# A change to a kernel

A Trainium2 kernel in raw Bass. Each change is traced through the code before it is run; then its result is given, and at the end why.

## The inputs

The reference program's inputs, by name, type and shape:

~~~text
x: float32 [4, 256, 128]
ctx_1024: float32 [4, 512, 128]
mask_BxS2_bk0: bool [4, 512]
mask_BxSxS2_bk1: bool [4, 256, 512]
L0_xattn_Wq: float32 [128, 128]
L0_xattn_bq: float32 [128]
L0_xattn_Wkv: float32 [256, 128]
L0_xattn_bkv: float32 [256]
L0_xattn_qn_w: float32 [8]
L0_xattn_qn_b: float32 [8]
L0_xattn_kn_w: float32 [8]
L0_xattn_kn_b: float32 [8]
L0_xattn_Wo: float32 [128, 128]
L0_xattn_bo: float32 [128]
L0_ffn_Wq: float32 [128, 128]
L0_ffn_bq: float32 [128]
L0_ffn_Wk: float32 [128, 128]
L0_ffn_bk: float32 [128]
L0_ffn_Wv: float32 [128, 128]
L0_ffn_bv: float32 [128]
L0_ffn_Wo: float32 [128, 128]
L0_ffn_bo: float32 [128]
L0_ffn_gW: float32 [128, 8]
L0_ffn_gb: float32 [8]
L0_ffn_W1: float32 [8, 128, 256]
L0_ffn_b1: float32 [8, 256]
L0_ffn_W2: float32 [8, 256, 128]
L0_ffn_b2: float32 [8, 128]
L0_ffn_ln1_g: float32 [128]
L0_ffn_ln1_b: float32 [128]
L0_ffn_ln2_g: float32 [128]
L0_ffn_ln2_b: float32 [128]
L1_xattn_Wq: float32 [128, 16, 8]
L1_xattn_bq: float32 [16, 8]
L1_xattn_Wk: float32 [128, 16, 8]
L1_xattn_bk: float32 [16, 8]
L1_xattn_Wv: float32 [128, 16, 8]
L1_xattn_bv: float32 [16, 8]
L1_xattn_Wo: float32 [16, 8, 128]
L1_xattn_bo: float32 [128]
L1_ffn_w_router: float32 [128, 8]
L1_ffn_b_router: float32 [8]
L1_ffn_w1: float32 [8, 128, 512]
L1_ffn_b1: float32 [8, 512]
L1_ffn_w2: float32 [8, 512, 128]
L1_ffn_b2: float32 [8, 128]
~~~

## The kernel

This version passes the check below. Parts that the changes do not touch are left out, as marked.

~~~python
import concourse.bass as bass
from concourse import mybir
from contextlib import ExitStack
F32 = mybir.dt.float32
BF16 = mybir.dt.bfloat16
U8 = mybir.dt.uint8
U32 = mybir.dt.uint32
ALU = mybir.AluOpType
ACT = mybir.ActivationFunctionType
AX = mybir.AxisListType
P = 128
B, SQ, SK, D = 4, 256, 512, 128
H, DH = 16, 8
TOK = B * SQ
NT = TOK // P
HU = 4
UPB = H // HU
UNITS = B * UPB
LEAD = 3
QT = SQ // P
E = 8
# ... lines 22 to 28 stand in the diff
MASKED = -(2.0 ** 99)
LOWEST = -3.0e38
ONES_PAIR = 1.0019378662109375
MINUS_ONES_PAIR = -1.0058441162109375
ISQ = DH ** -0.5
class Phase:
    def __init__(self, name, nk, sem, qk_norm, mask):
        self.name, self.nk, self.qk_norm, self.mask = name, nk, qk_norm, mask
        self.kw = nk * P
        kc = B * self.kw // CH
        jobs = []
        for c in range(kc):
            jobs.append(("k", c))
            if c < TOK // CH:
                jobs.append(("q", c))
        self.jobs = jobs
        self.vt = B * nk
        s = lambda what: sem(f"{name}_{what}")
        self.w_loaded = s("w_loaded")
        self.proj_ready = s("proj_ready")
        self.u_ready = qk_norm and s("u_ready")
        self.cent_ready = qk_norm and s("cent_ready")
        self.sq_ready = qk_norm and s("sq_ready")
        self.var_ready = qk_norm and s("var_ready")
        self.sd_ready = qk_norm and s("sd_ready")
        self.full_ready = s("full_ready")
        self.hi_ready = s("hi_ready")
        self.rest_ready = s("rest_ready")
# ... lines 57 to 63 stand in the diff
        self.v_masked = mask == "key" and s("v_masked")
        self.vcur_ready = s("vcur_ready")
        self.mcur_ready = mask == "full" and s("mcur_ready")
        self.max_ps = s("max_ps")
        self.max_done = s("max_done")
        self.max_half = mask == "full" and s("max_half")
        self.max_col = mask == "full" and s("max_col")
        self.max_row = s("max_row")
        self.max_placed = [s(f"max_placed{r}") for r in range(2)]
        self.st_ps = s("st_ps")
        self.exp_done = s("exp_done")
        self.pv_done = s("pv_done")
        self.o_ready = s("o_ready")
        self.ot_ps = s("ot_ps")
        self.rd_ready = s("rd_ready")
        self.norm_done = s("norm_done")
        self.att_ps = s("att_ps")
        self.att_ready = s("att_ready")
        self.out_ps = s("out_ps")
        self.out_done = s("out_done")
def batches(a, j):
    kind, c = a.jobs[j]
# ... lines 86 to 95 stand in the diff
        self.sd_ready = sem("norm_sd_ready")
        self.done = sem("norm_done")
        self.t_ps = sem("norm_t_ps")
        self.t_ready = sem("norm_t_ready")
class Norm:
    def __init__(self, i, halves_before, tiles_before, shared):
        self.i, self.half0, self.tile0 = i, halves_before, tiles_before
        self.var_ready, self.sd_ready, self.done = shared.var_ready, shared.sd_ready, shared.done
        self.t_ps, self.t_ready = shared.t_ps, shared.t_ready
class GateSemaphores:
    def __init__(self, sem):
        self.logit_ps = sem("gate_logit_ps")
        self.shifted = sem("gate_shifted")
        self.gate_exp = sem("gate_exp")
        self.weight_ready = sem("gate_weight_ready")
        self.wt_ps = sem("gate_wt_ps")
        self.wt_ready = sem("gate_wt_ready")
        self.b2_ps = sem("gate_b2_ps")
        self.acc_ready = sem("gate_acc_ready")
class Moe:
    def __init__(self, i, ft, sem, gates, act, topk):
        self.i, self.ft, self.act, self.topk, self.gates = i, ft, act, topk, gates
        s = lambda what: sem(f"moe{i}_{what}")
        self.small_loaded = s("small_loaded")
# ... lines 120 to 124 left out
def build(nc, I, out):
    ctx = ExitStack()
    with ctx:
        sb = lambda name, shape, dt=F32: ctx.enter_context(nc.sbuf_tensor(name, shape, dt))
        sem = lambda name: ctx.enter_context(nc.semaphore(name))
        PS = ctx.enter_context(nc.psum_tensor("PS", [P, 8, CH], F32))
        Kop = sb("Kop", [P, B * H, SK], BF16)
        Qop = sb("Qop", [P, B * H, SQ], BF16)
        Kself = Kop[:].rearrange("p a (c k) -> p (a c) k", k=SQ)[:, 0:B * H, :]
        scratch = sb("scratch", [P, 16 * CH])
        X = sb("X", [P, NT, D])
        XN = sb("XN", [P, NT, D])
        XB = sb("XB", [P, NT, D])
        xT = sb("xT", [P, TOK])
        ctxT = sb("ctxT", [P, B * SK])
        att = sb("att", [P, B, QT, D])
        parts = sb("parts", [P, 2, 3, CH], BF16)
        Vall = sb("Vall", [P, B * H, 4, DH + 1])
        Vcur = sb("Vcur", [P, 2, 4, HU, VW])
        mqk = sb("mqk", [P, B * QT, SK], BF16)
        mkq = sb("mkq", [P, B * 2, 2 * SQ], BF16)
        osb = sb("osb", [P, 2, SQ])
        mcur = sb("mcur", [P, 2, QT, SK], BF16)
        junk = parts[:].rearrange("p r s c -> p (r s) c")
# ... lines 149 to 152 left out
        ident = sb("ident", [P, P])
        identb = sb("identb", [P, P], BF16)
        cmat = sb("cmat", [P, P])
        gmat = sb("gmat", [P, P])
        iota = sb("iota", [P, E])
        keep = sb("keep", [P, B * 4])
        keepraw = sb("keepraw", [P, B * 4], U8)
# ... lines 160 to 173 left out
        mraw = att[:].rearrange("p b q c -> p (b q c)").bitcast(U8).rearrange("p (b k) -> p b k", k=SK)
        zrow = wT[0:1, :].bitcast(BF16)
        W = {}
        for p in "012":
            for n in "qkvo":
# ... lines 179 to 181 left out
            for n in "vo":
                W["b" + n + p] = sb(f"b{n}{p}", [P, D])
        lnw = sb("lnw", [P, 4])
        affine = [sb(f"affine{i}", [P, D]) for i in range(4)]
        gateW = [sb(f"gateW{i}", [P, E]) for i in range(2)]
        gateB = [sb(f"gateB{i}", [P, E]) for i in range(2)]
        b2s = [sb(f"b2s{i}", [E, D]) for i in range(2)]
        ubuf = scratch[:, 0:6 * CH].rearrange("p (j c) -> p j c", j=6)
        cbuf = scratch[:, 6 * CH:12 * CH].rearrange("p (j c) -> p j c", j=6)
        rbuf = scratch[:, 12 * CH:14 * CH].rearrange("p (j c) -> p j c", j=2)
        maskrow = scratch[0:1, 14 * CH:16 * CH].bitcast(BF16)
        maskrow_raw = scratch[0:1, 10 * CH:11 * CH].bitcast(U8)
        mkq_raw = scratch[:, 14 * CH:16 * CH].bitcast(U8).rearrange("p (b c) -> p b c", c=2 * SQ)
        prob = scratch[:].rearrange("p (r c) -> p r c", r=2)
        hid = scratch[:, 0:8 * CH].rearrange("p (r f c) -> p r f c", r=2, f=4)
# ... lines 197 to 203 stand in the diff
        maskrow_ready = sem("maskrow_ready")
        zerorow_ready = sem("zerorow_ready")
        mkq_ready = sem("mkq_ready")
        stored = sem("stored")
        dve_step = sem("dve_step")
        A = [Phase("ax", 4, sem, True, "key"), Phase("as", 2, sem, False, None),
             Phase("al", 4, sem, False, "full")]
        A[0].src = A[2].src = ctxT
        A[1].src = xT
        norms = NormSemaphores(sem)
        N = [Norm(i, 2 * (i - (i > 3)), NT * i + (i > 2), norms) for i in range(6)]
        gate_sems = GateSemaphores(sem)
        M = [Moe(0, 2, sem, gate_sems, ACT.Relu, 2), Moe(1, 4, sem, gate_sems, ACT.Gelu, 1)]
# ... lines 217 to 267 stand in the diff
            def place_max(a, u, par, half):
                sp.wait_ge(a.max_row, u + 1)
                for g in range(4):
# ... lines 271 to 288 stand in the diff
                    place_max(a, 2 * k, 0, k)
                    place_max(a, 2 * k + 1, 1, k)
            def experts(i, m):
                def load(e, slot, name):
                    w = m.ft * P
                    sp.dma_start(w1s[:, slot, 0:w + m.ft], I[f"w1{i}"][bass.ds(e, 1), :, :].rearrange("e p f -> p (e f)")).then_inc(m.w_loaded[slot], 16)
                    sp.dma_start(w2s[:, slot, 0:w], I[f"w2{i}"][bass.ds(e, 1), :, :].rearrange("e p f -> p (e f)")).then_inc(m.w_loaded[slot], 16)
                load(0, 0, "")
                load(1, 1, "")
                with sp.Fori(1, E // 2) as k:
                    sp.wait_ge(m.down_ps, (2 * k - 1) * NT)
# ... lines 300 to 313 stand in the diff
            sp.wait_ge(M[0].down_ps, E * NT)
            attention(A[2])
            sp.wait_ge(A[2].pv_done, UNITS)
            experts(1, M[1])
            sp.wait_ge(M[1].down_done, E * NT)
            sp.dma_start(out.rearrange("(t p) d -> p t d", p=P), XB[:]).then_inc(stored, 16)
            sp.wait_ge(stored, 16)
        @block.gpsimd
# ... lines 322 to 328 stand in the diff
            nc.gpsimd.memset(zrow, 0.0).then_inc(zerorow_ready, 1)
# ... lines 330 to 336 stand in the diff
                if not first:
                    pool.wait_ge(a.pv_done, u - 1)
                src = Vall[:, bass.ds(u * HU, HU), 0:a.nk, :].rearrange("p h k d -> p k h d")
                last = nc.gpsimd.tensor_copy(Vcur[:, par, 0:a.nk, :, 0:DH + 1], src)
                last.then_inc(a.vcur_ready, 1)
            def stage_mask(a, u, par, first=False):
                if a.mask == "full":
# ... lines 344 to 350 stand in the diff
                    for t in range(a.vt):
                        b, k = divmod(t, a.nk)
                        v = Vall[:, b * H:(b + 1) * H, k, :]
                        nc.gpsimd.tensor_scalar(v, v, keep[:, t:t + 1], None, ALU.mult).then_inc(a.v_masked, 1)
                    pool.wait_ge(a.v_masked, a.vt)
                else:
                    pool.wait_ge(a.v_ready, a.vt)
                stage_mask(a, 0, 0, True)
                stage_mask(a, 1, 1, True)
                stage(a, 0, 0, True)
                stage(a, 1, 1, True)
                stage_mask(a, 2, 0)
                stage_mask(a, 3, 1)
                stage_mask(a, 4, 0)
# ... lines 365 to 374 left out
                if a.mask == "key":
# ... lines 376 to 378 left out
        def _(act):
# ... lines 380 to 382 left out
            def norm_transposed(n):
                for half in range(2):
                    act.wait_ge(n.t_ps, n.half0 + half + 1)
                    nc.scalar.copy(xT[:, half * CH:(half + 1) * CH], PS[:, 6 + half, :]).then_inc(n.t_ready, 1)
            def prepare(a):
                nj = len(a.jobs)
# ... lines 389 to 397 left out
                for j in range(nj):
                    r = j % 2
                    act.wait_ge(a.full_ready, j + 1)
                    if j >= 2:
                        act.wait_ge(a.kept[r], kept_total(a, j - 2))
                    nc.scalar.copy(parts[:, r, 0, :], ubuf[:, j, :]).then_inc(a.hi_ready, 1)
                    act.wait_ge(a.rest_ready, j + 1)
                    nc.scalar.copy(parts[:, r, 1, :], rbuf[:, r, :]).then_inc(a.mid_ready, 1)
            def exps(a, u, par, first=False):
                if not first:
                    act.wait_ge(a.pv_done, u - 1)
                for s in range(2 * a.nk):
                    act.wait_ge(a.st_ps, u * 2 * a.nk + s + 1)
                    nc.scalar.activation(prob[:, par, s * CH:(s + 1) * CH], PS[:, 4 + s % 2, :],
                                         ACT.Exp).then_inc(a.exp_done, 1)
            def evacuate(a, u, par, first=False):
                act.wait_ge(a.pv_done, u + 1)
                if not first:
                    act.wait_ge(a.ot_ps, u - 1)
                nc.scalar.copy(osb[:, par, :], PS[:, 6, 0:SQ]).then_inc(a.o_ready, 1)
            def attention(i, a):
# ... lines 419 to 431 left out
                for half in range(2):
                    act.wait_ge(a.att_ps, half + 1)
                    nc.scalar.mul(xT[:, half * CH:(half + 1) * CH], PS[:, half, :],
# ... lines 435 to 440 left out
            def experts(i, m):
                def hidden(e, j, n0):
                    c = j % 2
                    if n0 is not None:
                        act.wait_ge(m.down_ps, n0)
                    for f in range(m.ft):
                        act.wait_ge(m.up_ps, (e * 2 + c) * m.ft + f + 1)
                        bank = (j * m.ft + f) % 4
                        nc.scalar.activation(hid[:, c, f, :], PS[:, bank, :], m.act,
                                             bias=w1s[:, j // 2, m.ft * P + f:m.ft * P + f + 1]).then_inc(m.hid_ready, 1)
                hidden(0, 0, None)
                hidden(0, 1, None)
                hidden(1, 2, 4)
                hidden(1, 3, 8)
# ... lines 455 to 461 stand in the diff
            prepare(A[0])
            attention(0, A[0])
            norm_sd(N[1])
            norm_transposed(N[1])
            prepare(A[1])
            attention(1, A[1])
            norm_sd(N[2])
            norm_transposed(N[2])
            gates(M[0])
            experts(0, M[0])
            norm_sd(N[3])
            norm_sd(N[4])
            norm_transposed(N[4])
            prepare(A[2])
            attention(2, A[2])
            norm_sd(N[5])
            norm_transposed(N[5])
            gates(M[1])
            experts(1, M[1])
        @block.vector
        def _(dve):
# ... lines 483 to 493 left out
            def over_tiles(t):
                return t[:].unsqueeze(1).to_broadcast([P, NT, D])
            def norm(n, src, dst, transposed=True):
                for t in range(NT):
                    count(V.bn_stats(stats[:, t, :], src[:, t, :]))
                sync()
                for t in range(NT):
                    count(V.bn_aggr(mv[:, t, :], stats[:, t, :]))
                sync()
                V.tensor_scalar(veps[:], mv[:, :, 1], 1e-5, None, ALU.add).then_inc(n.var_ready, 1)
                dve.wait_ge(n.sd_ready, n.i + 1)
                link(V.reciprocal(rs[:], sd[:]))
                for t in range(NT):
                    V.tensor_scalar(dst[:, t, :], src[:, t, :], mv[:, t, 0:1], rs[:, t:t + 1],
                                    ALU.subtract, ALU.mult).then_inc(n.done, 1)
                dve.wait_ge(n.done, n.tile0 + NT)
            def prepare(i, a):
                nj = len(a.jobs)
                dve.wait_ge(a.w_loaded, 16 * 8)
                for j, (kind, c) in enumerate(a.jobs):
                    dve.wait_ge(a.proj_ready, j + 1)
                    scale = ISQ if (kind == "q" and i == 1) else 1.0
                    ins = V.tensor_scalar(ubuf[:, j, :], PS[:, j, :], W[f"b{kind}{i}"][:], scale,
                                          ALU.add, ALU.mult)
                    ins.then_inc(a.u_ready if a.qk_norm else a.full_ready, 1)
                if a.qk_norm:
                    for j, (kind, c) in enumerate(a.jobs):
                        dve.wait_ge(a.sd_ready, j + 1)
                        link(V.reciprocal(ubuf[:, j, :], ubuf[:, j, :]))
                        link(V.tensor_tensor(cbuf[:, j, :], cbuf[:, j, :], ubuf[:, j, :], ALU.mult))
                        o = 0 if kind == "q" else 2
                        ins = V.tensor_scalar(ubuf[:, j, :], cbuf[:, j, :], lnw[:, o:o + 1],
                                              lnw[:, o + 1:o + 2], ALU.mult, ALU.add)
# ... lines 527 to 531 left out
            def split(a, j):
                r = j % 2
                dve.wait_ge(a.hi_ready, j + 1)
                V.tensor_tensor(rbuf[:, r, :], ubuf[:, j, :], parts[:, r, 0, :],
                                ALU.subtract).then_inc(a.rest_ready, 1)
                dve.wait_ge(a.mid_ready, j + 1)
                V.tensor_tensor(parts[:, r, 2, :], rbuf[:, r, :], parts[:, r, 1, :],
                                ALU.subtract).then_inc(a.parts_ready, 1)
            def values(i, a):
# ... lines 541 to 544 left out
                for t in range(a.vt):
                    b, k = divmod(t, a.nk)
                    if t % 4 == 0:
                        dve.wait_ge(a.v_ps, t // 4 + 1)
                    V.tensor_tensor(Vall[:, b * H:(b + 1) * H, k, 0:DH],
                                    PS[:, 6 + t // 4 % 2, t % 4 * D:(t % 4 + 1) * D].rearrange("p (h d) -> p h d", d=DH),
                                    W[f"bv{i}"][:].rearrange("p (h d) -> p h d", d=DH), ALU.add).then_inc(a.v_ready, 1)
            def maxima(a, u, par, first=False, finish=False):
                if not first:
                    dve.wait_ge(a.max_row, u - 1)
                if a.mask == "full":
                    dve.wait_ge(a.mcur_ready, u + 1)
                    dve.wait_ge(mqk_ready, 1)
                    for s in range(2 * a.nk):
                        if finish and s == a.nk:
                            normalise(a, u - LEAD - 2, 1 - par)
                        if s % 2 == 0:
                            dve.wait_ge(a.max_ps, u * 2 * a.nk + s + 2)
# ... lines 563 to 567 left out
                    dve.wait_ge(a.max_done, (u + 1) * a.nk)
                    V.tensor_copy(mst[:, par, 0:2 * a.nk], mstf[:, par, 0:2 * a.nk]).then_inc(a.max_col, 1)
                    dve.wait_ge(a.max_col, u + 1)
                else:
                    for p in range(a.nk):
                        if finish and p == a.nk // 2:
                            normalise(a, u - LEAD - 2, 1 - par)
                        dve.wait_ge(a.max_ps, u * 2 * a.nk + 2 * p + 2)
                        banks = PS[:, p % 2 * 2:p % 2 * 2 + 2, :]
                        if a.nk == 4:
                            V.tensor_reduce(mst[:, par, 2 * p:2 * p + 2], banks, AX.X, ALU.max).then_inc(a.max_done, 1)
                        else:
                            V.tensor_reduce(mst[:, par, 4 * p:4 * p + 4].rearrange("p (i q) -> p q i", q=2),
                                            banks.rearrange("p q (i k) -> p q i k", i=2), AX.X,
                                            ALU.max).then_inc(a.max_done, 1)
                    dve.wait_ge(a.max_done, (u + 1) * a.nk)
                if not first:
                    dve.wait_ge(a.max_placed[par], (u - par) * 32)
                V.transpose(mtr[:, par, :], mst[:, par, :]).then_inc(a.max_row, 1)
            def normalise(a, u, par, first=False):
                dve.wait_ge(a.ot_ps, u + 1)
                o = PS[:, 7, :].rearrange("p (r q h c) -> p r q h c", r=2, q=QT, h=HU)[:, 0]
                rd = rden[:, par, :].rearrange("p (q h) -> p q h", q=QT)
                V.reciprocal(rd, o[:, :, :, DH]).then_inc(a.rd_ready, 1)
                dve.wait_ge(a.rd_ready, u + 1)
                dst = att[:, bass.ds(u // UPB, 1), :, bass.ds(u % UPB * HU * DH, HU * DH)].rearrange(
                    "p b q (h d) -> p (b q) h d", h=HU)
                V.tensor_tensor(dst, o[:, :, :, 0:DH],
                                rd.unsqueeze(3).to_broadcast([P, QT, HU, DH]), ALU.mult).then_inc(a.norm_done, 1)
            def attention(i, a):
                maxima(a, 0, 0, True)
                maxima(a, 1, 1, True)
                maxima(a, 2, 0)
                maxima(a, 3, 1)
                maxima(a, 4, 0)
                if i == 0:
                    dve.wait_ge(mqk_ready, 1)
                maxima(a, 5, 1, finish=True)
                with dve.Fori(1, UNITS // 2 - 2) as k:
                    maxima(a, 2 * k + 4, 0, finish=True)
                    maxima(a, 2 * k + 5, 1, finish=True)
                for u in range(UNITS - LEAD - 2, UNITS):
                    normalise(a, u, u % 2)
            def project_out(i, a, res, dst):
                for t in range(NT):
                    dve.wait_ge(a.out_ps, t // 4 + 1)
                    V.tensor_tensor(dst[:, t, :], PS[:, 2 + t // 4, t % 4 * D:(t % 4 + 1) * D], res[:, t, :],
                                    ALU.add).then_inc(a.out_done, 1)
                dve.wait_ge(a.out_done, NT)
            def gates(i, m, res):
                g0, g1, g2, g3 = (g[:] for g in gl)
                dve.wait_ge(m.small_loaded, 16 * 3)
                dve.wait_ge(m.gates.logit_ps, m.i + 1)
                gb = gateB[i][:].unsqueeze(1).to_broadcast([P, NT, E])
                link(V.tensor_tensor(g2, PS[:, 0, 0:NT * E].rearrange("p (t e) -> p t e", e=E), gb, ALU.add))
                link(V.tensor_reduce(gs[:], g2, AX.X, ALU.max))
                per = gs[:].unsqueeze(2).to_broadcast([P, NT, E])
                V.tensor_tensor(g0, g2, per, ALU.subtract).then_inc(m.gates.shifted, 1)
                dve.wait_ge(m.gates.gate_exp, m.i + 1)
                link(V.tensor_reduce(gs[:], g1, AX.X, ALU.add))
                link(V.reciprocal(rs[:], gs[:]))
                link(V.tensor_tensor(g2, g1, rs[:].unsqueeze(2).to_broadcast([P, NT, E]), ALU.mult))
# ... lines 630 to 636 left out
                io = iota[:].unsqueeze(1).to_broadcast([P, NT, E])
                pick = lambda k: gif[:, :, k:k + 1].to_broadcast([P, NT, E])
                if m.topk == 1:
                    V.tensor_tensor(gw_[:], io, pick(0), ALU.is_equal).then_inc(m.gates.weight_ready, 1)
                else:
# ... lines 642 to 644 left out
                    V.tensor_tensor(gw_[:], g3, g2, ALU.mult).then_inc(m.gates.weight_ready, 1)
                dve.wait_ge(m.gates.weight_ready, m.i + 1)
                dve.wait_ge(m.gates.b2_ps, m.i + 1)
                V.tensor_tensor(XB[:], PS[:, 3:5, :].rearrange("p a (t d) -> p (a t) d", d=D), res[:],
                                ALU.add).then_inc(m.gates.acc_ready, 1)
                dve.wait_ge(m.gates.acc_ready, m.i + 1)
            def experts(i, m):
                def add(e, first=False):
                    for t in range(NT):
                        n = e * NT + t
                        dve.wait_ge(m.down_ps, n + 1)
                        if not first:
                            dve.wait_ge(m.down_done, n + 1 - NT)
                        V.scalar_tensor_tensor(XB[:, t, :], PS[:, 4 + t % 4, 0:D],
                                               gw_[:, t, bass.ds(e, 1)], XB[:, t, :],
                                               ALU.mult, ALU.add).then_inc(m.down_done, 1)
                add(0, True)
# ... lines 662 to 675 stand in the diff
            link(V.tensor_tensor(XB[:], X[:], over_tiles(W["bo0"]), ALU.add))
            attention(0, A[0])
            project_out(0, A[0], XB, X)
            norm(N[1], X, XN)
            dve.wait_ge(A[1].w_loaded, 16 * 8)
# ... lines 681 to 691 stand in the diff
            gates(0, M[0], XN)
            experts(0, M[0])
            norm(N[3], XB, XN)
            link(V.tensor_tensor(XN[:], XN[:], over_tiles(affine[2]), ALU.mult))
            link(V.tensor_tensor(XN[:], XN[:], over_tiles(affine[3]), ALU.add))
            link(V.tensor_tensor(X[:], X[:], XN[:], ALU.add))
            norm(N[4], X, XN)
            dve.wait_ge(A[2].w_loaded, 16 * 8)
            prepare(2, A[2])
            values(2, A[2])
            link(V.tensor_tensor(XB[:], X[:], over_tiles(W["bo2"]), ALU.add))
            attention(2, A[2])
            project_out(2, A[2], XB, X)
            norm(N[5], X, XN)
            gates(1, M[1], X)
            experts(1, M[1])
        @block.tensor
# ... lines 709 to 715 stand in the diff
                        pe.wait_ge(n.done, n.tile0 + NT + extra)
                    for t in range(4 * half, 4 * half + 4):
                        last = nc.tensor.transpose(PS[:, 6 + half, t % 4 * P:(t % 4 + 1) * P], XN[:, t, :], ident[:])
                    last.then_inc(n.t_ps, 1)
            def prepare(i, a, n):
                pe.wait_ge(a.w_loaded, 16 * 8)
                pe.wait_ge(ctx_loaded, 16)
                for j, (kind, c) in enumerate(a.jobs):
                    src = xT if kind == "q" else a.src
                    if j == 0 or src is xT:
                        pe.wait_ge(n.t_ready, n.half0 + 2)
                    mm(PS[:, j, :], W[f"{kind}{i}"][:], src[:, c * CH:(c + 1) * CH], start=True, stop=True).then_inc(a.proj_ready, 1)
                if a.qk_norm:
                    for j in range(len(a.jobs)):
                        pe.wait_ge(a.u_ready, j + 1)
                        mm(PS[:, j, :], cmat[:], ubuf[:, j, :], start=True, stop=True).then_inc(a.cent_ready, 1)
                    for j in range(len(a.jobs)):
                        pe.wait_ge(a.sq_ready, j + 1)
                        mm(PS[:, j, :], gmat[:], ubuf[:, j, :], start=True, stop=True).then_inc(a.var_ready, 1)
                for t in range(a.vt):
                    if t % 4 == 0 and t >= 8:
                        pe.wait_ge(a.v_ready, t - 4)
                    last = mm(PS[:, 6 + t // 4 % 2, t % 4 * D:(t % 4 + 1) * D], a.src[:, t * P:(t + 1) * P],
# ... lines 739 to 741 left out
            def max_slot(a, u, s, first=False):
                n = u * 2 * a.nk + s
                if s % 2 == 0 and not (first and s < 4):
                    pe.wait_ge(a.max_done, u * a.nk + s // 2 - 1)
                bank = s % 4
                hp, q = divmod(s, 2)
                if a.nk == 4:
                    last = mm(PS[:, bank, :], unit_head(Qop, u, hp, ROW_MAX, q * P, P),
                              unit_head(Kop, u, hp, ROW_MAX, 0, SK), start=True, stop=True)
                else:
                    for i in range(2):
                        last = mm(PS[:, bank, i * SQ:(i + 1) * SQ], unit_head(Qop, u, 2 * hp + i, ROW_MAX, q * P, P),
                                  unit_head(Kself, u, 2 * hp + i, ROW_MAX, 0, SQ), start=True, stop=True)
                last.then_inc(a.max_ps, 1)
            def unit_head(op, u, h, rows, first, n):
                return op[0:rows, bass.ds(u * HU + h, 1), first:first + n].rearrange("p o c -> p (o c)")
            def score_slot(a, u, s, first=False):
                n = u * 2 * a.nk + s
                if not (first and s < 2):
                    pe.wait_ge(a.exp_done, n - 1)
                bank = 4 + s % 2
                h, kt0 = divmod(2 * s, a.nk)
                K = Kop if a.nk == 4 else Kself
                if a.mask == "full":
                    mm(PS[:, bank, :], identb[:], mkq[:, bass.ds(u // UPB * 2 + s % 2, 1), :].rearrange("p o k -> p (o k)"),
                       start=True, stop=False, skip_group_check=True)
                for kk in range(2):
                    last = mm(PS[:, bank, kk * SQ:(kk + 1) * SQ],
                              unit_head(K, u, h, KROWS, (kt0 + kk) * P, P), unit_head(Qop, u, h, KROWS, 0, SQ),
                              start=a.mask != "full", stop=True, skip_group_check=True)
                last.then_inc(a.st_ps, 1)
            def value_tile(a, u, par, kt):
                for h in range(HU):
                    last = mm(PS[32 * h:32 * h + 32, 6, 0:SQ], Vcur[:, par, kt, h, :],
                              prob[:, par, (h * a.nk + kt) * SQ:(h * a.nk + kt + 1) * SQ],
                              start=kt == 0, stop=kt == a.nk - 1)
                if kt == a.nk - 1:
                    last.then_inc(a.pv_done, 1)
            def to_tokens(a, u, par, first=False):
                pe.wait_ge(a.o_ready, u + 1)
                if not first:
                    pe.wait_ge(a.norm_done, u)
                for q in range(QT):
                    last = nc.tensor.transpose(PS[:, 7, q * P:(q + 1) * P], osb[:, par, q * P:(q + 1) * P], ident[:])
                last.then_inc(a.ot_ps, 1)
            def step(a, u, par, half, maxes=True, scores=True, values=True, tokens=True, first=False, ftok=False):
                if scores:
                    pe.wait_ge(a.max_placed[par], half * 64 + 64)
                for i in range(a.nk):
                    if tokens and i == a.nk // 2:
                        to_tokens(a, u - 2, par, ftok)
                    for s in (2 * i, 2 * i + 1):
                        if maxes:
                            max_slot(a, u + LEAD, s)
                        if scores:
                            score_slot(a, u, s, first)
                    if values:
                        if i == 0:
                            pe.wait_ge(a.exp_done, u * 2 * a.nk)
                            pe.wait_ge(a.vcur_ready, u)
                            if not first_values(u):
                                pe.wait_ge(a.o_ready, u - 1)
                        value_tile(a, u - 1, 1 - par, i)
# ... lines 805 to 813 stand in the diff
                for u in range(LEAD):
                    for s in range(2 * a.nk):
                        max_slot(a, u, s, first=u == 0)
# ... lines 817 to 822 stand in the diff
                step(a, UNITS - 3, 1, UNITS // 2 - 2, maxes=False)
                step(a, UNITS - 2, 0, UNITS // 2 - 1, maxes=False)
                step(a, UNITS - 1, 1, UNITS // 2 - 1, maxes=False)
                step(a, UNITS, 0, 0, maxes=False, scores=False)
                to_tokens(a, UNITS - 1, 1)
                pe.wait_ge(a.norm_done, UNITS)
                for half in range(2):
                    for t in range(4 * half, 4 * half + 4):
                        last = nc.tensor.transpose(PS[:, half, t % 4 * P:(t % 4 + 1) * P], att[:, t // QT, t % QT, :], ident[:])
                    last.then_inc(a.att_ps, 1)
                for t in range(NT):
                    if t % 4 == 0:
                        pe.wait_ge(a.att_ready, t // 4 + 1)
                    last = mm(PS[:, 2 + t // 4, t % 4 * D:(t % 4 + 1) * D], xT[:, t * P:(t + 1) * P], W[f"o{i}"][:],
# ... lines 837 to 839 left out
            def gates(i, m, n):
                pe.wait_ge(m.small_loaded, 16 * 3)
                pe.wait_ge(n.t_ready, n.half0 + 2)
                for t in range(NT):
                    last = mm(PS[:, 0, t * E:(t + 1) * E], xT[:, t * P:(t + 1) * P], gateW[i][:], start=True, stop=True)
                last.then_inc(m.gates.logit_ps, 1)
                pe.wait_ge(m.gates.weight_ready, m.i + 1)
                for t in range(NT):
                    last = nc.tensor.transpose(PS[0:E, 1 + t // 4, t % 4 * P:(t % 4 + 1) * P], gw_[:, t, :], ident[:])
                last.then_inc(m.gates.wt_ps, 1)
                pe.wait_ge(m.gates.wt_ready, m.i + 1)
                for t in range(NT):
                    last = mm(PS[:, 3 + t // 4, t % 4 * D:(t % 4 + 1) * D], wT[:, t * P:(t + 1) * P], b2s[i][:], start=True, stop=True)
                last.then_inc(m.gates.b2_ps, 1)
                pe.wait_ge(m.gates.acc_ready, m.i + 1)
            def experts(i, m):
                def up(e, j, first=False):
# ... lines 857 to 859 left out
                    for f in range(m.ft):
                        n = (e * 2 + c) * m.ft + f
                        if not (first and c * m.ft + f < 4):
                            pe.wait_ge(m.hid_ready, n - 3)
                        mm(PS[:, (j * m.ft + f) % 4, :], w1s[:, j // 2, f * P:(f + 1) * P],
                           xT[:, c * CH:(c + 1) * CH], start=True, stop=True).then_inc(m.up_ps, 1)
                def down(e, j, first=False):
                    c = j % 2
                    pe.wait_ge(m.hid_ready, (e * 2 + c + 1) * m.ft)
                    for t in range(4):
                        n = e * NT + 4 * c + t
                        if not (first and c == 0):
# ... lines 872 to 893 left out
            norm_transpose(N[0])
            pe.wait_ge(identb_ready, 1)
            prepare(0, A[0], N[0])
            attention(0, A[0])
            norm_transpose(N[1])
            prepare(1, A[1], N[1])
            attention(1, A[1])
            norm_transpose(N[2], 1)
            gates(0, M[0], N[2])
            experts(0, M[0])
            norm_transpose(N[4])
            prepare(2, A[2], N[4])
            attention(2, A[2])
            norm_transpose(N[5])
            gates(1, M[1], N[5])
            experts(1, M[1])
def kernel(**inputs):
# ... lines 911 to 916 left out
    heads = lambda a: np.repeat(a, H)
    by_dim = lambda a: rows(a.reshape(-1, H, DH).transpose(0, 2, 1).reshape(-1, D))
    centre = np.kron(np.eye(DH) - np.full((DH, DH), 1.0 / DH), np.eye(H)).astype(np.float32)
    mean = np.kron(np.full((DH, DH), 1.0 / DH), np.eye(H)).astype(np.float32)
# ... lines 921 to 928 left out
    a = {
        "x": rows(g["x"].reshape(TOK, D)),
        "ctxT": rows(g["ctx_1024"].reshape(B * SK, D).T),
        "mask0_row": rows(m0.reshape(1, B * SK)),
        "mask0_col": rows(m0.reshape(B * SK // P, P).T),
        "mask1_qk": rows(m1.reshape(B * QT, P, SK).transpose(1, 0, 2)),
        "mask1_kq": rows(m1.reshape(B, SQ, SK // P, P).transpose(3, 0, 2, 1).reshape(P, B * 2, 2 * SQ)),
        "minus_ones": np.full((1, B * H * SK // 4), MINUS_ONES_PAIR, np.float32),
        "ident": np.eye(P, dtype=np.float32), "cmat": centre, "gmat": mean,
        "lnw": rows(np.stack([heads(g[x0 + n]) for n in ("qn_w", "qn_b", "kn_w", "kn_b")], 1)),
# ... lines 939 to 946 left out
        "gateW0": g[xf + "gW"], "gateB0": g[xf + "gb"], "b20": g[xf + "b2"],
        "w10": up(g[xf + "W1"], g[xf + "b1"], 2), "w20": down(g[xf + "W2"], 2),
        "gateW1": g[f1 + "w_router"], "gateB1": g[f1 + "b_router"], "b21": g[f1 + "b2"],
# ... lines 950 to 952 left out
    aps = {n: nc.dram_tensor("in_" + n, v.shape, mybir.dt.from_np(v.dtype), kind="ExternalInput").ap()
           for n, v in a.items()}
    out = nc.dram_tensor("out", (TOK, D), F32, kind="ExternalOutput").ap()
    build(nc, aps, out)
    r = run_bass_kernel_spmd(nc, [{"in_" + n: v for n, v in a.items()}], core_ids=[0])
    return r.results[0]["out"].reshape(B, SQ, D)
~~~

## The check

Each version is built for the chip and then run in the instruction-level simulator with its race detector on. The run must end, and the outputs must be finite and agree with the reference within bounds. A version can fail by a data race, a semaphore race, a deadlock, NaN or inf, wrong values, a read of memory that it has not written, or a refusal by the build. The simulator fills memory that was never written with NaN and refuses most reads of bytes that still belong to an earlier tile.

## Change 1, to the kernel above

~~~diff
--- before.py
+++ after.py
@@ -22,7 +22,7 @@
 CH = 512
 QPART = (0, 0, 0, 1, 1, 2)
 KPART = (0, 1, 2, 0, 1, 0)
-K_RUNS = ((0, 3), (3, 2), (5, 1))
+RUNS = ((0, 3), (3, 2), (5, 1))
 ROW_MASK, ROW_MAX = 64, 96
 KROWS = ROW_MAX + 1
 VW = 32
@@ -57,7 +57,8 @@
         self.mid_ready = s("mid_ready")
         self.parts_ready = s("parts_ready")
         self.kept = [s(f"kept{r}") for r in range(2)]
-        self.placed = s("placed")
+        self.placed = [s("placed_early"), s("placed_late")]
+        self.early = max(j for j, (kind, c) in enumerate(jobs) if c * CH < 2 * (self.kw if kind == "k" else SQ)) + 1
         self.maskrow_placed = mask != "full" and s("maskrow_placed")
         self.v_ps = s("v_ps")
         self.v_ready = s("v_ready")
@@ -86,10 +87,10 @@
     w = a.kw if kind == "k" else SQ
     return range(c * CH // w, (c + 1) * CH // w), w
 def kept_total(a, j):
-    return sum(16 * len(batches(a, i)[0]) for i in range(j % 2, j + 1, 2))
-def placed_total(a):
-    return sum(16 * len(batches(a, j)[0]) * len(K_RUNS if a.jobs[j][0] == "k" else QPART)
-               for j in range(len(a.jobs)))
+    return sum(16 * (1 if a.jobs[i][0] == "k" else len(RUNS)) for i in range(j % 2, j + 1, 2))
+def placed_total(a, late):
+    jobs = range(a.early, len(a.jobs)) if late else range(a.early)
+    return sum(16 * len(batches(a, j)[0]) * (len(RUNS) if a.jobs[j][0] == "k" else 1) for j in jobs)
 class NormSemaphores:
     def __init__(self, sem):
         self.var_ready = sem("norm_var_ready")
@@ -197,7 +198,8 @@
         w1s = scratch[:, 8 * CH:8 * CH + 2 * (CH + 4)].rearrange("p (r c) -> p r c", r=2)
         w2s = scratch[:, 11 * CH:13 * CH].rearrange("p (r c) -> p r c", r=2)
         x_loaded, ctx_loaded, const_loaded = sem("x_loaded"), sem("ctx_loaded"), sem("const_loaded")
-        masks_loaded = sem("masks_loaded")
+        masks_loaded, mask1_loaded = sem("masks_loaded"), sem("mask1_loaded")
+        affine_loaded = sem("affine_loaded")
         pool_rows = sem("pool_rows")
         pool_const = sem("pool_const")
         dve_const = sem("dve_const")
@@ -217,51 +219,51 @@
         identb_ready = sem("identb_ready")
         mqk_ready = sem("mqk_ready")
         bcast = lambda ap, n: ap.partition_broadcast(n)
-        kept_q = nc.dram_tensor("kept_q", (B, 3 * DH, H, SQ), BF16, kind="Internal").ap()
-        kept_k = {nk: nc.dram_tensor(f"kept_k{nk}", (B, 3 * DH, H, nk * P), BF16, kind="Internal").ap()
+        kept_q = nc.dram_tensor("kept_q", (len(QPART) * DH, H, B, SQ), BF16, kind="Internal").ap()
+        kept_k = {nk: nc.dram_tensor(f"kept_k{nk}", (3 * DH, H, B, nk * P), BF16, kind="Internal").ap()
                   for nk in (2, 4)}
         block = ctx.enter_context(nc.Block())
         @block.sync
         def _(sp):
             sp.dma_start(X[:], I["x"].rearrange("(t p) d -> p t d", p=P)).then_inc(x_loaded, 16)
-            sp.dma_start(maskrow_raw, I["mask0_row"]).then_inc(masks_loaded, 16)
-            sp.dma_start(keepraw[:], I["mask0_col"]).then_inc(masks_loaded, 16)
-            for n, t in (("ident", ident), ("cmat", cmat), ("gmat", gmat)):
-                sp.dma_start(t[:], I[n]).then_inc(const_loaded, 16)
-            sp.dma_start(lnw[:], I["lnw"]).then_inc(const_loaded, 16)
+            sp.dma_start(ident[:], I["ident"]).then_inc(const_loaded, 16)
             sp.dma_start(ctxT[:], I["ctxT"]).then_inc(ctx_loaded, 16)
-            for i, a in enumerate(A):
-                for n in "qkvo":
+            def load_weights(i, a):
+                for n in "kqvo":
                     sp.dma_start(W[f"{n}{i}"][:], I[f"w{n}{i}"]).then_inc(a.w_loaded, 16)
                 for n in "qk":
                     sp.dma_start(W[f"b{n}{i}"][:], I[f"b{n}{i}"]).then_inc(a.w_loaded, 16)
                 for n in "vo":
                     sp.dma_start(W[f"b{n}{i}"][:], bcast(I[f"b{n}{i}"], P)).then_inc(a.w_loaded, 16)
-            for i in range(4):
-                sp.dma_start(affine[i][:], bcast(I[f"affine{i}"], P)).then_inc(const_loaded, 16)
-            for i, m in enumerate(M):
-                sp.dma_start(gateW[i][:], I[f"gateW{i}"]).then_inc(m.small_loaded, 16)
-                sp.dma_start(gateB[i][:], bcast(I[f"gateB{i}"], P)).then_inc(m.small_loaded, 16)
-                sp.dma_start(b2s[i][:], I[f"b2{i}"]).then_inc(m.small_loaded, 16)
-            sp.dma_start(mraw, I["mask1_qk"]).then_inc(masks_loaded, 16)
+            load_weights(0, A[0])
+            for n, t in (("cmat", cmat), ("gmat", gmat), ("lnw", lnw)):
+                sp.dma_start(t[:], I[n]).then_inc(const_loaded, 16)
+            sp.dma_start(maskrow_raw, I["mask0_row"]).then_inc(masks_loaded, 16)
+            sp.dma_start(keepraw[:], I["mask0_col"]).then_inc(masks_loaded, 16)
+            sp.dma_start(mraw, I["mask1_qk"]).then_inc(mask1_loaded, 16)
             def place_parts(a):
                 def place(j):
                     sp.wait_ge(a.kept[j % 2], kept_total(a, j))
+                    bs = batches(a, j)[0]
                     k = a.jobs[j][0] == "k"
+                    if a.mask == "key":
+                        sp.wait_ge(pool_rows, 2 if not k else 1 if bs[0] == 0 else bs[-1] + 2)
                     op = (Kop if a.nk == 4 else Kself) if k else Qop
                     back = (kept_k[a.nk] if k else kept_q)
-                    for b in batches(a, j)[0]:
-                        for first, n in (K_RUNS if k else [(t, 1) for t in range(len(QPART))]):
-                            part = (KPART if k else QPART)[first]
-                            sp.dma_start(op[first * DH:(first + n) * DH, b * H:(b + 1) * H, :],
-                                         back[b, part * DH:(part + n) * DH, :, :]).then_inc(a.placed, 16)
+                    for b in bs:
+                        for row, src, n in ([(first, KPART[first], n) for first, n in RUNS] if k else [(0, 0, len(QPART))]):
+                            sp.dma_start(op[row * DH:(row + n) * DH, b * H:(b + 1) * H, :],
+                                         back[src * DH:(src + n) * DH, :, b, :]).then_inc(a.placed[j >= a.early], 16)
                 for j, (kind, c) in enumerate(a.jobs):
                     sp.wait_ge(a.parts_ready, j + 1)
-                    bs, w = batches(a, j)
-                    back = kept_k[a.nk] if kind == "k" else kept_q
-                    for i, b in enumerate(bs):
-                        sp.dma_start(back[b].rearrange("(s d) h t -> (d h) s t", s=3),
-                                     parts[:, j % 2, :, i * w:(i + 1) * w]).then_inc(a.kept[j % 2], 16)
+                    back = (kept_k[a.nk] if kind == "k" else kept_q).rearrange("(s d) h b t -> (d h) s (b t)", d=DH)
+                    back = back[:, :, c * CH:(c + 1) * CH]
+                    if kind == "k":
+                        sp.dma_start(back, parts[:, j % 2, :, :]).then_inc(a.kept[j % 2], 16)
+                    else:
+                        for part, (first, n) in enumerate(RUNS):
+                            sp.dma_start(back[:, first:first + n, :],
+                                         parts[:, j % 2, part:part + 1, :].to_broadcast([P, n, CH])).then_inc(a.kept[j % 2], 16)
                     if j:
                         place(j - 1)
                 place(len(a.jobs) - 1)
@@ -271,18 +273,19 @@
                     dst = Qop[ROW_MAX:ROW_MAX + 1, bass.ds(u * HU, HU), :].rearrange(
                         "o h (q g j) -> o (h q) g j", q=QT, g=4)[:, :, g, :]
                     sp.dma_start(dst, mtr[32 * g:32 * g + HU * QT, par, :]).then_inc(a.max_placed[par], 16)
+            def mask_rows(row, a):
+                for b in range(B):
+                    sp.dma_start(Kop[ROW_MASK:ROW_MASK + 1, b * H:(b + 1) * H, :],
+                                 row[:, b * SK:(b + 1) * SK].unsqueeze(1).to_broadcast([1, H, SK])).then_inc(a.maskrow_placed, 16)
             def attention(a):
+                place_parts(a)
                 if a.mask == "key":
                     sp.wait_ge(pool_rows, B + 1)
                     for half in range(2):
                         sp.dma_start(Kop[ROW_MAX:ROW_MAX + 1, half * 32:(half + 1) * 32, :].rearrange("o a k -> o (a k)").bitcast(F32),
                                      I["minus_ones"]).then_inc(a.maskrow_placed, 16)
                     sp.wait_ge(maskrow_ready, 1)
-                    for h in range(H):
-                        sp.dma_start(
-                            Kop[ROW_MASK:ROW_MASK + 1, :, :].rearrange("o (b h) k -> o b h k", h=H)[:, :, h, :],
-                            maskrow.rearrange("o (b k) -> o b k", b=B)).then_inc(a.maskrow_placed, 16)
-                place_parts(a)
+                    mask_rows(maskrow, a)
                 place_max(a, 0, 0, 0)
                 place_max(a, 1, 1, 0)
                 with sp.Fori(1, UNITS // 2) as k:
@@ -300,14 +303,19 @@
                     load(2 * k, 0, "")
                     sp.wait_ge(m.down_ps, 2 * k * NT)
                     load(2 * k + 1, 1, "")
+            for i in (1, 2):
+                load_weights(i, A[i])
+            for i in range(4):
+                sp.dma_start(affine[i][:], bcast(I[f"affine{i}"], P)).then_inc(affine_loaded, 16)
+            for i, m in enumerate(M):
+                sp.dma_start(gateW[i][:], I[f"gateW{i}"]).then_inc(m.small_loaded, 16)
+                sp.dma_start(gateB[i][:], bcast(I[f"gateB{i}"], P)).then_inc(m.small_loaded, 16)
+                sp.dma_start(b2s[i][:], I[f"b2{i}"]).then_inc(m.small_loaded, 16)
             attention(A[0])
             sp.wait_ge(A[0].pv_done, UNITS)
-            sp.dma_start(mkq_raw, I["mask1_kq"]).then_inc(masks_loaded, 16)
+            sp.dma_start(mkq_raw, I["mask1_kq"]).then_inc(mask1_loaded, 16)
             sp.wait_ge(zerorow_ready, 1)
-            for h in range(H):
-                sp.dma_start(
-                    Kop[ROW_MASK:ROW_MASK + 1, :, :].rearrange("o (b h) k -> o b h k", h=H)[:, :, h, :],
-                    zrow.rearrange("o (b k) -> o b k", b=B)).then_inc(A[1].maskrow_placed, 16)
+            mask_rows(zrow, A[1])
             attention(A[1])
             sp.wait_ge(A[1].pv_done, UNITS)
             experts(0, M[0])
@@ -322,7 +330,8 @@
         def _(pool):
             for b in range(B):
                 nc.gpsimd.memset(Kop[:, b * H:(b + 1) * H, :].bitcast(F32), 0.0).then_inc(pool_rows, 1)
-            nc.gpsimd.memset(Qop[:].bitcast(F32), ONES_PAIR).then_inc(pool_rows, 1)
+                if b == 0:
+                    nc.gpsimd.memset(Qop[:].bitcast(F32), ONES_PAIR).then_inc(pool_rows, 1)
             nc.gpsimd.memset(Vcur[:], 0.0)
             nc.gpsimd.memset(mst[:], 0.0)
             nc.gpsimd.memset(eps6[:], 1e-6)
@@ -330,7 +339,7 @@
             for e in range(E):
                 nc.gpsimd.memset(iota[:, e:e + 1], float(e))
             nc.gpsimd.memset(Vall[:], 1.0).then_inc(pool_const, 1)
-            pool.wait_ge(masks_loaded, 16 * 3)
+            pool.wait_ge(mask1_loaded, 16)
             nc.gpsimd.tensor_scalar(mqk[:], mraw, MASKED, None,
                                     ALU.mult).then_inc(mqk_ready, 1)
             def stage(a, u, par, first=False):
@@ -344,7 +353,10 @@
                     if not first:
                         pool.wait_ge(a.max_row, u - 1)
                     nc.gpsimd.tensor_copy(mcur[:, par, :, :], mqk[:, bass.ds(u // UPB * QT, QT), :]).then_inc(a.mcur_ready, 1)
-            for a in A:
+            for i, a in enumerate(A):
+                if i == 1:
+                    pool.wait_ge(mask1_loaded, 32)
+                    nc.gpsimd.tensor_scalar(mkq[:], mkq_raw, MASKED, None, ALU.mult).then_inc(mkq_ready, 1)
                 if a.mask == "key":
                     pool.wait_ge(a.v_ready, a.vt)
                     pool.wait_ge(dve_const, 1)
@@ -455,7 +467,7 @@
                 with act.Fori(1, E // 2) as k:
                     for j in range(4):
                         hidden(2 * k + j // 2, j, k * 16 + 4 * (j - 1))
-            act.wait_ge(const_loaded, 16 * 8)
+            act.wait_ge(const_loaded, 16 * 4)
             nc.scalar.copy(identb[:], ident[:]).then_inc(identb_ready, 1)
             norm_sd(N[0])
             norm_transposed(N[0])
@@ -662,14 +674,14 @@
                 with dve.Fori(1, E) as e:
                     add(e)
                 dve.wait_ge(m.down_done, E * NT)
-            dve.wait_ge(masks_loaded, 16 * 3)
+            dve.wait_ge(x_loaded, 16)
+            norm(N[0], X, XN)
+            dve.wait_ge(masks_loaded, 16 * 2)
             V.tensor_copy(keep[:], keepraw[:]).then_inc(dve_const, 1)
             link(V.tensor_copy(maskrow, maskrow_raw))
             V.tensor_scalar(maskrow, maskrow, 1.0, -MASKED, ALU.subtract, ALU.mult).then_inc(maskrow_ready, 1)
             dve.wait_ge(maskrow_ready, 1)
-            dve.wait_ge(x_loaded, 16)
-            norm(N[0], X, XN)
-            dve.wait_ge(const_loaded, 16 * 8)
+            dve.wait_ge(const_loaded, 16 * 4)
             link(V.tensor_scalar(lnw[:, 0:2], lnw[:, 0:2], ISQ, None, ALU.mult))
             prepare(0, A[0])
             values(0, A[0])
@@ -681,11 +693,10 @@
             link(V.tensor_tensor(XB[:], XN[:], over_tiles(W["bo1"]), ALU.add))
             prepare(1, A[1])
             values(1, A[1])
-            dve.wait_ge(masks_loaded, 16 * 4)
-            V.tensor_scalar(mkq[:], mkq_raw, MASKED, None, ALU.mult).then_inc(mkq_ready, 1)
             attention(1, A[1])
             project_out(1, A[1], XB, XB)
             norm(N[2], XB, XN)
+            dve.wait_ge(affine_loaded, 16 * 4)
             link(V.tensor_tensor(XN[:], XN[:], over_tiles(affine[0]), ALU.mult))
             V.tensor_tensor(XN[:], XN[:], over_tiles(affine[1]), ALU.add).then_inc(N[2].done, 1)
             dve.wait_ge(N[2].done, N[2].tile0 + NT + 1)
@@ -709,7 +720,7 @@
         def _(pe):
             mm = nc.tensor.matmul
             def norm_transpose(n, extra=0):
-                pe.wait_ge(const_loaded, 16 * 8)
+                pe.wait_ge(const_loaded, 16 * 4)
                 for half in range(2):
                     pe.wait_ge(n.done, n.tile0 + 4 * half + 4)
                     if extra:
@@ -805,9 +816,9 @@
             def first_values(u):
                 return isinstance(u, int) and u == 1
             def attention(i, a):
-                pe.wait_ge(a.placed, placed_total(a))
+                pe.wait_ge(a.placed[0], placed_total(a, False))
                 if i < 2:
-                    pe.wait_ge(a.maskrow_placed, 16 * (H + 2 * (i == 0)))
+                    pe.wait_ge(a.maskrow_placed, 16 * (B + 2 * (i == 0)))
                 pe.wait_ge(a.v_ready, a.vt)
                 if i == 1:
                     pe.wait_ge(mkq_ready, 1)
@@ -817,6 +828,7 @@
                 step(a, 0, 0, 0, values=False, tokens=False, first=True)
                 step(a, 1, 1, 0, tokens=False)
                 step(a, 2, 0, 1, ftok=True)
+                pe.wait_ge(a.placed[1], placed_total(a, True))
                 with pe.Fori(1, UNITS // 2 - 2) as k:
                     step(a, 2 * k + 1, 1, k)
                     step(a, 2 * k + 2, 0, k + 1)
~~~

### Trace

1. Hunks in order.
- `K_RUNS` becomes `RUNS`.
- `placed` becomes two semaphores, with the split index `early`.
- `kept_total` and `placed_total` are recounted.
- `mask1_loaded` and `affine_loaded` are new semaphores.
- DRAM `kept_q` becomes (48, 16, 4, 256). `kept_k` becomes (24, 16, 4, nk*128).
- The SP loads are reordered. `place_parts` gets new DMAs and `pool_rows` waits.
- `mask_rows` uses one DMA per batch and runs after `place_parts`.
- The later weights, affine and gate loads move down. `mkq_raw` increments `mask1_loaded`.
- Pool fills Qop after batch 0 of Kop, and now makes `mkq`.
- `const_loaded` waits fall from 8 to 4 DMAs (ACT, DVE, PE).
- DVE runs `norm(N[0])` before the mask conversion and waits for `affine_loaded`.
- PE waits for `placed[0]` at the start and for `placed[1]` after three steps.

2. Shapes. A K write goes to `(s d) h b t -> (d h) s (b t)`, giving [128, 3, 512] against `parts[:, r, :, :]`. A Q write has s = 6. RUNS (0,3), (3,2), (5,1) broadcast parts 0, 1, 2, which equals QPART. K placements copy 24, 16 and 8 rows from source row 0, giving KPART (0,1,2,0,1,0). Q copies 48 rows in one DMA. All destinations step partitions only through dim 0. The layouts agree.

3. Counts. For nk=4 the jobs are k0,q0,k1,q1,k2,k3. Parity 0 is k0,k1,k2, one kept DMA each: 16, 32, 48. Parity 1 is q0,q1,k3: 48, 96, 112. `place(j-1)` runs when jobs up to j have been issued, so no later DMA of parity j-1 can fill the count. Each wait asks for everything issued on that semaphore, so partial DMA increments cannot satisfy it early.

4. Early set. For nk=4, `c*CH < 2*512` takes k0,k1 and `c*CH < 512` takes q0, so the greatest j is 2 and early is 3. Early placements are 3 + 2 + 3 = 8 DMAs, 128. Late ones are q1 (2), k2 (3), k3 (3), also 128. For nk=2, jobs k0,q0,k1,q1 give early 2: 6 + 2 = 8 DMAs, with the same number late. `a.placed[j >= a.early]` indexes with a bool and matches `placed_total`.

5. Does PE read a late batch too soon? Before the second wait, maxima reach u = 2 + LEAD = 5. Units 0 to 5 lie in batches 0 and 1, since UPB = 4. The loop starts at step 3, maxima 6, after `pe.wait_ge(a.placed[1], ...)`. Operand reads are covered.

6. Pool fills. `pool_rows` counts Kop0 = 1, Qop = 2, Kop1 = 3, Kop2 = 4, Kop3 = 5. K batch 0 waits 1, batch b waits b+2, Q waits 2. The increments come from successive instructions of one queue, each on completion. Before the minus-ones rows, SP waits B+1 = 5. Mask rows go to partition 64, maxima rows to 96, parts to 0..47, so they do not overlap. `maskrow_placed` totals 2+4 for ax and 4 for as, matching PE's waits.

7. Mask buffers. `maskrow_raw` is scratch 10..11*CH, converted by DVE before `prepare(0)`, whose cbuf overlays it. `maskrow` is at 14..16*CH, outside ubuf, cbuf and rbuf. PE waits for its DMAs before scores let ACT write prob. `mkq_raw` arrives after `A[0].pv_done`; Pool waits for 32 and PE waits for `mkq_ready` before attention 1. The first wait, 16, cannot mix with the second DMA, which depends on attention 0 and therefore on Pool passing that wait. No cycle: SP issues the second mask before anything needing Pool's phase 1.

8. Loads. `const_loaded` has ident, cmat, gmat, lnw: 64. Affine has its own 64, waited for before `affine[0]` is used, and the later affine uses follow on DVE. The gate loads keep three each. SP issues phases 1 and 2 weights before attention 0, so those waits are satisfiable.

9. DRAM reuse. Phase 1 writes `kept_q` after `A[0].pv_done` = UNITS. PE reached it only past both placed waits, so the old reads are over. Phase 2 is alike.

10. What else did the removed full wait protect? The old line was `pe.wait_ge(a.placed, placed_total(a))`. Every placement follows its kept DMA, so it also meant that all reads of `parts` had finished. `junk = parts[:].rearrange("p r s c -> p (r s) c")` covers the same bytes. The printed unmasked branch of `maxima` writes `mst` directly and has no scratch output, so phases 0 and 1 show no use of junk. The full-mask branch fills `mstf` in omitted lines (563 to 567). Its scratch output is not visible, yet junk, with six 512-wide bf16 slots, appears in no printed instruction, and a masked row maximum is the place that needs such an output.

11. Phase 2 by hand. SP places jobs 0, 1 and 2; place(2) is issued after the job 3 kept DMAs and before the job 4 kept DMA. `placed[0]` = 128 therefore says nothing of kept DMA 4 (parts slot r=0) or 5 (r=1). PE's other waits are `v_ready` = 16, which follows DVE's splits but not those DMAs, and `mkq_ready`, long met. PE then issues `max_slot(0, ...)`, `max_ps` rises, and DVE enters the full-mask maxima for unit 0.

12. Is there another edge from kept DMAs 4 and 5 to DVE? ACT waits `kept_total(a, j - 2)`, so job 5 proves only job 3. `mcur_ready` comes from Pool after `v_ready`. `max_row` and `max_placed` waits are absent for unit 0 (`first`), and PE's first `max_placed` wait comes only in `step(a, 0, ...)`. The full `placed[1]` wait comes after units 0 to 5 of maxima were issued. In the printed lines nothing orders the reads of either half of `parts` before a junk write, whichever slot it uses. Lines 527 to 531 and 541 to 544 are omitted and could hold a wait, but none was needed before.

13. In time, the last kept DMA carries roughly 2 µs fixed cost, while sixteen value additions run on DVE first; real overlap may be narrow, but the pair remains unordered. The counts, layouts, early batches and moved masks all close. The only fault found is the loss of the kept-DMA to junk ordering in phase 2. It depends on junk being written in the omitted full-mask lines. The forecast is a data race between a kept DMA reading `parts` and a Vector write through `junk`.

Verdict before the run: it fails with a data race (chance of passing: 36 in 100).

### Result

The version failed with a data race.

~~~text
RaceCondition: Single-core race (core 0)
WRITE(parts) without proper synchronization with prior op READ(parts) that updates al_kept0 to 48, but this WRITE only waited on al_kept0 >= 32. The prior op is SDMA packets on HWDGE queue of SP (qSPDynamicHW) engines 0,1,2,3,4,5,6,7,8,9,10,11,12,13,14,15 (#264 on engine 0).
Prior Instruction I-433 :  SP DMACopy wait:S[al_parts_ready]>=5 out=[dt.bfloat16@kept_k4_set+1024:[[2048, 128], [262144, 3], [1, 512]]] in=[dt.bfloat16@parts_set:[[3072, 128], [512, 3], [1, 512]]] queue=qSPDynamicHW mode=Copy oob_is_err=True cce_op=AluOpType.bypass single_packet=False ant_dge_precooked=True  update:S[al_kept0]+=16
Current Instruction I-2590 : DVE TENSOR_TENSOR_REDUCE_ADD_MAX out=[dt.bfloat16@parts_set:[[3072, 128], [1, 512]], dt.float32@mstf_set:[[64, 128], [1, 1]]] in=[dt.float32@PS_set:[[4096, 128], [1, 512]], dt.bfloat16@mcur_set:[[2048, 128], [1, 512]], -300000000000000000000000000000000000000, 1] isa_opcode=174 verify=True op_name=TENSOR_TENSOR_REDUCE_ADD_MAX rd1_en=True subdim=0 shape=CustomDveShape.TTSS imm2=0.0 row=1 perf_max=0 stateful=False 
~~~

## Trying a fix

Steps 10 to 12 found it: I-433, job 4's kept DMA (`al_kept0` to 48), reads `parts` while I-2590 on DVE writes it. DVE's own knowledge ends at 32. DVE must wait for both kept totals before its first full-mask maximum, which keeps PE's early start.

~~~diff
--- before.py
+++ after.py
@@ -608,4 +608,7 @@
                                 rd.unsqueeze(3).to_broadcast([P, QT, HU, DH]), ALU.mult).then_inc(a.norm_done, 1)
             def attention(i, a):
+                if a.mask == "full":
+                    for r in range(2):
+                        dve.wait_ge(a.kept[r], kept_total(a, len(a.jobs) - 2 + r))
                 maxima(a, 0, 0, True)
                 maxima(a, 1, 1, True)
~~~

Jobs 4 and 5 are the last of each parity, so the waits ask for 48 on `al_kept0` and 112 on `al_kept1`, all that is ever issued there. The kept DMAs need only splits that DVE has already made, so no cycle arises. Phases 0 and 1 show no `junk` write, and their later reuse of `parts` follows PE's late wait. A fault hidden behind the first race remains the main risk. Chance of passing: 88 in 100.

The patched version passed the check.

The pass confirms that the two waits before `maxima(a, 0, 0, True)` close the race; the patched version was not run on a chip. It is a cure. PE's split waits stay, but unit 0's first maximum on DVE now waits for the kept DMAs of jobs 4 and 5, so that overlap is given up. No run tested the wait for 112 alone, and whether slot 1 needs it rests on left-out lines.

## Why change 1 failed

The rule comes from the message and the DMA page of the Trainium skill: only the full completion count shows that a DMA is finished.

Before the change PE's wait for all of `placed` protected `parts`: each placement followed its kept DMA, so the first `max_ps` implied that those reads were over. After it, `placed[0]` covers jobs 0 to 2 only, and the first `max_ps` says nothing of job 4's kept DMA.

A chip has the same missing edge. If the write overtook the read, k2's kept parts would be corrupted. Such a chip run was not run.

The trace in hindsight. The forecast was right. Steps 10 to 12 decided it, and the message confirms the kept DMA of job 4. One detail in step 11 is false: PE waits for `mkq_ready` only under `if i == 1:`, so phase 2 has no such wait. The forecast does not depend on it. Step 1 says that `mask_rows` runs after `place_parts`; that is false for phase 1, where `mask_rows(zrow, A[1])` comes before `attention(A[1])` and so before its `place_parts`. The rows do not overlap, so nothing turns on it.

Recounted: parity totals 16, 32, 48 and 48, 96, 112; early and late placements 128 each; `v_ready` 16.

Step 10 rested on left-out lines for the write through `junk`; the message settles that for slot 0. The same gap for job 5 and slot 1, raised in steps 11 and 12, is not named by the message; the patched version orders that slot too, with the wait for 112. Step 13's view of a narrow overlap stays a guess.

To carry over. When one completion wait is split so that work starts on an early part, list every buffer the full wait also released, aliases such as `junk` over `parts` included, and for each access that the early part does not cover, find an order that still puts it before the buffer's reuse.
